# A change to a kernel

A Trainium2 kernel in raw Bass. Each change is traced through the code before it is run; then its result is given, and at the end why.

## The inputs

From the reference program:

~~~python
kernel_name = 'mk_gnn_ffn_d2_gnn_r32_921f54'
~~~

The reference program's inputs, by name, type and shape:

~~~text
x: float32 [3125, 256]
src: int32 [50000]
dst: int32 [50000]
edge_type_8: int32 [50000]
node_type_4: int32 [3125]
L0_gnn_W_qkv: float32 [256, 768]
L0_gnn_b_qkv: float32 [768]
L0_gnn_W_out: float32 [256, 256]
L0_gnn_b_out: float32 [256]
L0_ffn_gamma: float32 [256]
L0_ffn_beta: float32 [256]
L0_ffn_Wr: float32 [256, 8]
L0_ffn_br: float32 [8]
L0_ffn_W1: float32 [8, 256, 512]
L0_ffn_b1: float32 [8, 512]
L0_ffn_W2: float32 [8, 512, 256]
L0_ffn_b2: float32 [8, 256]
L1_gnn_k_linears: float32 [4, 256, 256]
L1_gnn_q_linears: float32 [4, 256, 256]
L1_gnn_v_linears: float32 [4, 256, 256]
L1_gnn_a_linears: float32 [4, 256, 256]
L1_gnn_relation_att: float32 [8, 4, 64, 64]
L1_gnn_relation_msg: float32 [8, 4, 64, 64]
L1_gnn_relation_pri: float32 [8, 4]
L1_gnn_skip: float32 [4]
L1_ffn_W_gat: float32 [256, 16]
L1_ffn_att_src: float32 [4, 4]
L1_ffn_att_dst: float32 [4, 4]
L1_ffn_b_gat: float32 [16]
L1_ffn_ln_gamma: float32 [16]
L1_ffn_ln_beta: float32 [16]
L1_ffn_W1: float32 [4, 256, 512]
L1_ffn_b1: float32 [4, 512]
L1_ffn_W2: float32 [4, 512, 256]
L1_ffn_b2: float32 [4, 256]
L1_ffn_edge_index: int32 [2, 32768]
~~~

## The kernel

This version passes the check below. Parts that the changes do not touch are left out, as marked.

~~~python
from contextlib import ExitStack, contextmanager
import numpy as np
import concourse.bass as bass
from concourse import mybir
P = 128
N, D = 3125, 256
NT = 25
NP = NT * P
GROUP = 5
E0 = 50000
ET = 392
ETP = 400
# ... lines 13 to 17 left out
Q = 4
S = U // Q
# ... lines 20 to 22 left out
H = 8
# ... lines 24 to 30 left out
    def __init__(self, eng, sem, start=0, base=None):
        self.eng, self.sem, self.n, self.base = eng, sem, start, base
# ... lines 33 to 45 left out
    def sem(self, name):
        self.nsem += 1
        self.sems.append(self.nc.alloc_semaphore(name=f"{name}_{self.nsem}"))
        return self.sems[-1]
# ... lines 50 to 56 left out
    def sb(self, ctx, name, shape, dt=F32):
        self.nsem += 1
        return ctx.enter_context(self.nc.sbuf_tensor(f"{name}_{self.nsem}", shape, dt))
# ... lines 60 to 64 left out
def bc(ap, shape):
    return ap.to_broadcast(list(shape))
# ... lines 67 to 71 left out
    k.ident = k.sb(ctx, "ident", [P, P])
# ... lines 73 to 78 left out
    k.mean = k.sb(ctx, "mean", [P, NT])
    k.rstd = k.sb(ctx, "rstd", [P, NT])
# ... lines 81 to 106 left out
    k.ntype = k.sb(ctx, "ntype", [P, NP])
# ... lines 108 to 131 left out
        pt = [k.ps(c, f"pt{i}") for i in range(4)]
        s_load, s_gload, s_const, s_v, s_cnt, s_rec, s_recd = [k.sem(x) for x in
            ("loaded", "gate_loaded", "const_done", "dve", "counts_summed", "rec_ready", "rec_stored")]
        s_step, s_got, s_tr, s_loc, s_locd = [k.sem(x) for x in ("steps_ready", "got", "turned", "loc_ready", "loc_stored")]
# ... lines 136 to 272 left out
def tile_of(t3, t, n=1):
    return t3[:, bass.ds(t, n), :].rearrange("p a b -> p (a b)")
def held(j):
    return 0 if j == 0 else 1
# ... lines 277 to 281 left out
        xn = k.sb(c, "xn", [P, GROUP, D])
        xt = k.sb(c, "xt", [P, GROUP, 2, P])
        stage = k.sb(c, "stage", [P, GROUP, 2 * D])
        pt = [k.ps(c, f"pt{i}") for i in range(2)]
        pa = [k.ps(c, f"pa{i}") for i in range(2)]
        pb = [k.ps(c, f"pb{i}") for i in range(2)]
        s_w, s_xn, s_tr, s_xt, s_mm, s_out = [k.sem(x) for x in
            ("w_loaded", "xn_ready", "turned", "xt_ready", "qkv_ready", "staged")]
# ... lines 290 to 307 left out
                def norm(i, j, first):
                    t = i * GROUP + j
                    if not first:
                        e.wait_ge(s_tr, t - GROUP + 1)
                    e.tensor_scalar(xn[:, j, :], tile_of(k.x, t), k.mean[:, bass.ds(t, 1)],
                                    k.rstd[:, bass.ds(t, 1)], ALU.subtract, ALU.mult).then_inc(s_xn, 1)
# ... lines 314 to 322 left out
                def turn(i, first):
                    for j in range(GROUP):
                        norm(i, j, first)
                    for j in range(GROUP):
                        emit(i, j, first)
# ... lines 328 to 332 left out
                def turn(i, first):
                    for j in range(GROUP):
                        t = i * GROUP + j
                        a.wait_ge(s_tr, t + 1)
                        if not first:
                            a.wait_ge(s_mm, t - GROUP + 1)
                        a.activation(xt[:, j, :, :], pt[j % 2][:, 0:256].rearrange("p (c n) -> p c n", c=2),
                                     ACT.Copy).then_inc(s_xt, 1)
# ... lines 341 to 346 left out
                def turn(i, first):
                    for j in range(GROUP):
                        t = i * GROUP + j
                        pe.wait_ge(s_xn, t + 1)
                        if not first or j >= 2:
                            pe.wait_ge(s_xt, t - held(j))
                        for c_ in range(2):
                            ins = pe.transpose(pt[j % 2][:, c_ * P:(c_ + 1) * P], xn[:, j, c_ * P:(c_ + 1) * P],
                                               k.ident[:, :])
                        ins.then_inc(s_tr, 1)
                    for j in range(GROUP):
                        t = i * GROUP + j
                        pe.wait_ge(s_xt, t + 1)
                        if not first or j >= 2:
                            pe.wait_ge(s_out, t - held(j))
                        for half, (out, lo, hi) in enumerate(((pb[j % 2][:, 0:256], 0, 256), (pa[j % 2][:, :], 256, 768))):
                            for c_ in range(2):
                                ins = pe.matmul(out, xt[:, j, c_, :], w[:, c_, lo:hi], start=(c_ == 0), stop=(c_ == 1))
                        ins.then_inc(s_mm, 1)
# ... lines 366 to 385 left out
        pq = [k.ps(c, f"pq{i}", [P, Q * D]) for i in range(2)]
        s_first, s_idx, s_hot, s_q, s_prod, s_part, s_add, s_let = [k.sem(x) for x in
            ("score_first", "idx_ready", "hot_ready", "q_picked", "product", "part_ready", "added", "fetch_let")]
# ... lines 389 to 458 left out
                def turn(i, first):
                    tiles = load(i * U)
                    for j in range(S):
                        n = i * S + j
                        pick(n, j, i)
                        if not first or j >= 1:
                            multiply(n - 1, (j - 1) % S, i + (1 if j else 0))
                        if not first or j >= 2:
                            add(n - 2, j % 2, tiles[j * Q:j * Q + Q])
                        if not first or j >= 1:
                            reduce(n - 1, (j - 1) % S)
# ... lines 470 to 480 left out
def softmax_numerators(k, score, ex, scale, vv, idx, v_d, v_idx, v_rows):
    nc, io = k.nc, k.io
    L = CG * P
    with ExitStack() as c:
# ... lines 485 to 498 left out
        pt = [k.ps(c, f"pt{i}") for i in range(7)]
# ... lines 500 to 503 left out
        s_dif, s_ex, s_exd, s_got, s_b, s_bk = [k.sem(x) for x in
# ... lines 505 to 610 left out
def edge_messages(k, ex, acc, vv, idx, v_d, v_idx, v_rows, heads):
# ... lines 612 to 614 left out
    with ExitStack() as c:
# ... lines 616 to 619 left out
        s_gap, s_first, s_idx, s_msg, s_exc, s_pick, s_mm, s_acc, s_let = [k.sem(x) for x in
            ("gap_ready", "msg_first", "idx_ready", "msg_ready", "ex_ready", "pick_ready", "summed", "added", "fetch_let")]
        s_g = [k.sem(f"rows_in{b}") for b in range(S)]
        with k.block() as block:
# ... lines 624 to 634 left out
            def _(a):
                with a.Fori(0, TURNS) as i:
                    for j in range(S):
                        n, b = i * S + j, j % 2
                        a.wait_ge(s_pick, n + 1)
                        for r in range(Q):
                            ins = a.activation(gap[:, b, r, :], k.iota[:, :], ACT.Abs,
                                               bias=k.step_neg[:, bass.ds(n * Q + r, 1)])
# ... lines 643 to 648 left out
            def _(e):
# ... lines 650 to 654 left out
                def make(n, j, i, first):
                    b = j % 2
                    e.wait_ge(s_mm, n + 1)
# ... lines 658 to 665 left out
                def next_indices(n, j):
                    e.wait_ge(s_msg, n + 1)
                    e.tensor_copy(idx[:, j, :], v_idx[:, bass.ds(n * Q + S * Q, Q)]).then_inc(s_idx, 1)
                def adds(n, b, node):
                    e.wait_ge(s_mm, n + 3)
                    for r in range(Q):
                        e.wait_ge(s_acc, n * Q + r + 1)
                        to = acc[:, bass.ds(node[r], 1), :].rearrange("p a w -> p (a w)")
                        e.tensor_tensor(to, to, pm[b * Q + r][:, 0:W], ALU.add).then_inc(s_acc, 1)
                def turn(i, first):
                    node = load(i * U + (LAG - Q))
                    for j in range(S):
                        n = i * S + j
                        make(n, j, i, first)
                        if not first or j:
                            adds(n - 1, (j - 1) % 2, node[j * Q:j * Q + Q])
                        next_indices(n, j)
                load = registers(k, e, k.step_block, NT - 1, "node")
                turn(0, True)
                with e.Fori(1, TURNS) as i:
# ... lines 686 to 690 left out
            def _(pe):
                def turn(i, first):
                    for j in range(S):
                        n, b = i * S + j, j % 2
                        pe.wait_ge(s_pick, n + 3)
                        pe.wait_ge(s_exc, n + 1)
                        pe.wait_ge(s_msg, n + 1)
                        if not first or j >= 2:
                            pe.wait_ge(s_acc, n * Q - (Q - 1))
                        for r in range(Q):
                            ins = pe.matmul(pm[b * Q + r][:, 0:W], pick[:, b, r, :], msg[:, b, r, :], start=True,
                                            stop=True)
                        ins.then_inc(s_mm, 1)
                turn(0, True)
                with pe.Fori(1, TURNS) as i:
                    turn(i, False)
def reciprocal_sums(k, e, s_v, acc, rden):
    done = Chain(e, s_v)
    done(e.tensor_scalar(rden[:, :, :], acc[:, :, D:], 1e-30, None, ALU.max))
    done(e.reciprocal(rden[:, :, :], rden[:, :, :]))
def finish0(k, acc):
    nc, io = k.nc, k.io
    with ExitStack() as c:
        w = k.sb(c, "wout", [P, 2, D])
        b = k.sb(c, "bout", [P, D])
        rden = k.sb(c, "rden", [P, NT, H])
        hn = k.sb(c, "hn", [P, GROUP, D])
        xn = k.sb(c, "xn", [P, GROUP, D])
        xt = k.sb(c, "xt", [P, GROUP, 2, P])
        pt = [k.ps(c, f"pt{i}") for i in range(2)]
        py = [k.ps(c, f"py{i}") for i in range(2)]
        neg = k.sb(c, "neg", [P, NP // 4], BF)
        s_neg, s_cleared = k.sem("neg_ready"), k.sem("mask_cleared")
        s_w, s_v, s_a, s_b, s_hn, s_tr, s_xt, s_mm, s_y, s_x = [k.sem(x) for x in
            ("w_loaded", "dve", "normed", "scaled", "h_ready", "turned", "xt_ready", "product", "biased", "x_ready")]
        with k.block() as block:
            @block.sync
            def _(sp):
# ... lines 729 to 732 left out
                for t in range(NT):
                    sp.dma_start(clear[t], bc(neg[:, :].unsqueeze(1), (P, 4, NP // 4))).then_inc(s_cleared, 16)
                sp.wait_ge(s_cleared, 16 * NT)
            @block.vector
            def _(e):
# ... lines 738 to 766 stand in the diff
                def turn(i, first):
                    for j in range(GROUP):
                        t = i * GROUP + j
                        a.wait_ge(s_tr, t + 1)
                        if not first:
                            a.wait_ge(s_mm, t - GROUP + 1)
                        a.activation(xt[:, j, :, :], pt[j % 2][:, 0:256].rearrange("p (c n) -> p c n", c=2),
                                     ACT.Copy).then_inc(s_xt, 1)
                turn(0, True)
                with a.Fori(1, NT // GROUP) as i:
                    turn(i, False)
# ... lines 778 to 804 stand in the diff
    with k.block() as block:
        @block.vector
        def _(e):
            with e.Fori(0, NT // GROUP) as i:
                for j in range(GROUP):
                    t = i * GROUP + j
                    e.tensor_scalar(tile_of(out, t), tile_of(x, t), k.mean[:, bass.ds(t, 1)],
                                    k.rstd[:, bass.ds(t, 1)], ALU.subtract, ALU.mult).then_inc(s_v, 1)
            e.wait_ge(s_v, NT)
def columns(k, x, xnt, router, w_router, R, affine):
    nc, io = k.nc, k.io
    with ExitStack() as c:
        wr = k.sb(c, "wr", [P, 2, R])
        gb = k.sb(c, "gb", [P, 2, 2])
        xn = k.sb(c, "xn", [P, GROUP, D])
# ... lines 820 to 827 stand in the diff
            def _(sp):
                sp.dma_start(wr[:, :, :], io[w_router].rearrange("(c p) n -> p c n", p=P)).then_inc(s_w, 16)
                if affine:
                    for n, name in enumerate(affine):
# ... lines 832 to 852 stand in the diff
                def turn(i, first):
                    for j in range(GROUP):
                        t = i * GROUP + j
# ... lines 856 to 869 stand in the diff
                    turn(i, False)
# ... lines 871 to 888 stand in the diff
                        for h in range(2):
# ... lines 890 to 898 stand in the diff
        b = k.sb(c, "b", [P, E])
        work = k.sb(c, "work", [P, NT, E])
# ... lines 901 to 905 left out
        s_b, s_v, s_d, s_e = [k.sem(x) for x in ("b_loaded", "dve", "gap_ready", "exp_ready")]
        wide = lambda a: bc(a[:, :].unsqueeze(2), (P, NT, E))
        iota = bc(k.iota[:, 0:E].unsqueeze(1), (P, NT, E))
        with k.block() as block:
            if b_router:
                @block.sync
                def _(sp):
                    sp.dma_start(b[:, :], row_bc(io[b_router], P)).then_inc(s_b, 16)
            @block.vector
            def _(e):
                done = Chain(e, s_v)
                if b_router:
                    e.wait_ge(s_b, 16)
                    done(e.tensor_tensor(score[:, :, :], score[:, :, :], bc(b[:, :].unsqueeze(1), (P, NT, E)), ALU.add))
                done(e.tensor_copy(work[:, :, :], score[:, :, :]))
                for n in range(2):
# ... lines 922 to 925 left out
                    done(e.tensor_tensor(one[n][:, :, :], cand[:, :, :], wide(pick), ALU.is_equal))
# ... lines 927 to 929 left out
                done(e.tensor_tensor(m[1][:, :], m[1][:, :], m[0][:, :], ALU.subtract))
# ... lines 931 to 942 left out
def mark_mask(k, block, c):
# ... lines 944 to 947 left out
    def _(g):
# ... lines 949 to 958 left out
        with g.Fori(0, GT // 2 - 1) as i:
            for b in range(2):
                g.wait_ge(s_mark, i * 32 + 16 * b + 16)
                scatter(1 - b)
                g.tensor_copy(idx[:, b:b + 1], k.mask_pos[:, bass.ds(i * 2 + b + 2, 1)]).then_inc(s_i, 1)
# ... lines 964 to 967 left out
def experts(k, xnt, gate, E):
# ... lines 969 to 972 left out
    with ExitStack() as c:
# ... lines 974 to 980 left out
        py = [k.ps(c, f"py{i}") for i in range(2)]
        s_w, s_h, s_g, s_y, s_b, s_x = [k.sem(x) for x in
            ("w_loaded", "hidden", "gelu_ready", "product", "biased", "x_ready")]
        with k.block() as block:
# ... lines 985 to 993 left out
            def _(pe):
                pe.wait_ge(s_w, 64)
                def hidden(i, n, first):
                    if not first:
                        pe.wait_ge(s_g, i * E + n - 1)
                    for f in range(FC):
                        for h in range(2):
                            ins = pe.matmul(ph[n % 2][:, f * P:(f + 1) * P], w1[:, n, h, f * P:(f + 1) * P],
                                            xnt[:, h, bass.ds(i * P, P)], start=(h == 0), stop=(h == 1))
                    ins.then_inc(s_h, 1)
                def output(i, n, first):
                    pe.wait_ge(s_g, i * E + n + 1)
                    if not first:
                        pe.wait_ge(s_b, i * E + n - 1)
# ... lines 1008 to 1011 left out
                def turn(i, first):
                    hidden(i, 0, first)
                    for n in range(E):
                        if n + 1 < E:
                            hidden(i, n + 1, first and n + 1 < 2)
                        output(i, n, first and n < 2)
                turn(0, True)
                with pe.Fori(1, NT) as i:
                    turn(i, False)
            @block.scalar
            def _(a):
                a.wait_ge(s_w, 64)
                def turn(i, first):
                    for n in range(E):
                        a.wait_ge(s_h, i * E + n + 1)
                        if not (first and n < 2):
                            a.wait_ge(s_y, i * E + n - 1)
                        for f in range(FC):
                            ins = a.activation(ht[:, n % 2, f, :], ph[n % 2][:, f * P:(f + 1) * P], ACT.Gelu,
                                               bias=b1s[:, n, f:f + 1])
                        ins.then_inc(s_g, 1)
                turn(0, True)
                with a.Fori(1, NT) as i:
                    turn(i, False)
            @block.vector
            def _(e):
                e.wait_ge(s_w, 64)
                e.sem_inc(s_x, 1)
                with e.Fori(0, NT) as i:
                    for n in range(E):
                        e.wait_ge(s_y, i * E + n + 1)
                        e.tensor_tensor(y[:, n % 2, :], py[n % 2][:, 0:D], b2s[:, n, :], ALU.add).then_inc(s_b, 1)
                        e.wait_ge(s_b, i * E + n + 1)
                        e.wait_ge(s_x, i * E + n + 1)
                        e.scalar_tensor_tensor(tile_of(k.x, i), y[:, n % 2, :],
                                               tile_of(gate, i)[:, n:n + 1], tile_of(k.x, i),
                                               ALU.mult, ALU.add).then_inc(s_x, 1)
                e.wait_ge(s_x, NT * E + 1)
def project1(k, qres):
    nc, io = k.nc, k.io
    T, R = 4, 8
    with ExitStack() as c:
        w = k.sb(c, "wkvq", [P, 3, T, 2, D])
# ... lines 1055 to 1061 stand in the diff
        pk = k.ps(c, "pk")
        pq = k.ps(c, "pq")
        po = [k.ps(c, f"po{i}") for i in range(4)]
        s_w, s_blk, s_v, s_xn, s_tr, s_xm, s_kv, s_q, s_kvt, s_qs = [k.sem(x) for x in
            ("w_loaded", "rel_loaded", "dve", "xn_ready", "turned", "masked", "kv_ready", "q_ready",
             "kvt_ready", "q_kept")]
        s_o, s_od, s_oa, s_rel = [k.sem(x) for x in ("out_ready", "out_kept_dve", "out_kept_act", "rel_scaled")]
        s_st = [k.sem(f"stored{j}") for j in range(2)]
        kv_to = [x.rearrange("(t p r) d -> p t (r d)", p=P, r=R) for x in (k.kr_d, k.vr_d)]
        with k.block() as block:
            @block.sync
            def _(sp):
                for n, name in enumerate(("k_linears", "v_linears", "q_linears")):
                    sp.dma_start(w[:, n, :, :, :], io[name].rearrange("t (c p) o -> p t c o", p=P)).then_inc(s_w, 16)
                sp.dma_start(pri[:, :, :].rearrange("p r h -> p (r h)"), row_bc(io["pri"], P)).then_inc(s_w, 16)
                for n, name in enumerate(("att_t", "msg")):
# ... lines 1078 to 1080 left out
                def turn(i, first):
                    for j in range(GROUP):
                        t = i * GROUP + j
                        sp.wait_ge(s_od, (t + 1) * 4)
                        sp.wait_ge(s_oa, (t + 1) * 4)
                        for n in range(2):
                            sp.dma_start(kv_to[n][:, bass.ds(t, 1), :].rearrange("p a f -> p (a f)"),
                                         stage[:, j % 2, n, :, :].rearrange("p r d -> p (r d)")
                                         ).then_inc(s_st[j % 2], 16)
                with sp.Fori(0, NT // GROUP) as i:
# ... lines 1091 to 1093 left out
            def free_stage(eng, i, j, first):
                uses = (3, 2)[j % 2]
                if not first or j >= 2:
# ... lines 1097 to 1103 stand in the diff
            @block.vector
            def _(e):
                done = Chain(e, s_v)
                e.wait_ge(s_w, 64)
                e.wait_ge(s_blk, 16 * 8)
                done(e.tensor_scalar(pri[:, :, :], pri[:, :, :], 0.125, None, ALU.mult))
                for h in range(4):
                    o = (h % 2) * 64
# ... lines 1112 to 1142 stand in the diff
                    for j in range(GROUP):
                        t = i * GROUP + j
                        free_stage(a, i, j, first)
                        a.wait_ge(s_kv, t + 1)
                        a.activation(kvt[:, j % 2, :, :], pk[:, :].rearrange("p (m n) -> p m n", m=4),
                                     ACT.Copy).then_inc(s_kvt, 1)
                        a.wait_ge(s_q, t + 1)
                        a.activation(tile_of(qres, t), pq[:, 0:D], ACT.Copy).then_inc(s_qs, 1)
                        for m in range(1, 8, 2):
                            a.wait_ge(s_o, t * 8 + m + 1)
                            a.activation(stage_head(j, m), po[m % 4][:, :].rearrange("p (r d) -> p r d", r=R),
                                         ACT.Copy).then_inc(s_oa, 1)
                turn(0, True)
                with a.Fori(1, NT // GROUP) as i:
                    turn(i, False)
            @block.tensor
# ... lines 1159 to 1166 stand in the diff
                    for h in range(2):
# ... lines 1168 to 1179 stand in the diff
                            pe.wait_ge(s_qs, t)
                        for m in range(4):
                            for n in range(T):
# ... lines 1183 to 1210 stand in the diff
    with ExitStack() as c:
        w = k.sb(c, "wa", [P, T, 2, D])
        skip = k.sb(c, "skip", [P, T])
        rden = k.sb(c, "rden", [P, NT, H])
        hn = k.sb(c, "hn", [P, GROUP, D])
        xm = k.sb(c, "xm", [P, GROUP, T, 2, P])
        pt = [k.ps(c, f"pt{i}") for i in range(2)]
        py = [k.ps(c, f"py{i}") for i in range(2)]
        s_w, s_v, s_sig, s_wr, s_hn, s_tr, s_xm, s_mm, s_x = [k.sem(x) for x in
            ("w_loaded", "dve", "sigmoid", "w_ready", "h_ready", "turned", "masked", "product", "x_ready")]
        with k.block() as block:
# ... lines 1222 to 1230 left out
            def _(e):
                done = Chain(e, s_v)
                reciprocal_sums(k, e, k.sem("sums"), acc, rden)
                e.wait_ge(s_w, 32)
                e.wait_ge(s_sig, 1)
# ... lines 1236 to 1283 stand in the diff
                        for n in range(T):
                            for h in range(2):
# ... lines 1286 to 1294 stand in the diff
    nc, io = k.nc, k.io
    E, F = 4, 512
    FC = F // P
    B = 8
    with ExitStack() as c:
# ... lines 1300 to 1303 left out
        mask = k.sb(c, "mask", [P, 2, NP], BF)
# ... lines 1305 to 1314 left out
        pt = [k.ps(c, f"pt{i}") for i in range(4)]
        ph = [k.ps(c, f"ph{i}") for i in range(2)]
        py = [k.ps(c, f"py{i}") for i in range(2)]
        s_w, s_v, s_t, s_tk, s_row, s_all, s_mx, s_cp = [k.sem(x) for x in
            ("w_loaded", "dve", "turned", "row_kept", "row_ready", "row_spread", "maxima", "maxima_kept")]
# ... lines 1320 to 1334 left out
        with k.block() as block:
            @block.sync
            def _(sp):
# ... lines 1338 to 1341 left out
                for j in range(2):
                    sp.dma_start(mask[:, j, :], rows[:, j, :]).then_inc(s_m[j], 16)
# ... lines 1344 to 1362 left out
            def _(g):
# ... lines 1364 to 1366 left out
                def fetch(n, b, i):
                    g.wait_ge(s_rk, n + 1)
                    g.tensor_copy(idx[:, b, :], k.gpair[:, bass.ds(n * B, B), 1]).then_inc(s_idx, 1)
# ... lines 1370 to 1375 left out
                def keep(n, b, turns):
                    g.wait_ge(s_rows[b], turns * (16 * B))
                    g.tensor_copy(rs_all[:, bass.ds(n * B, B), :], rs[:, b, :, :]).then_inc(s_rk, 1)
# ... lines 1379 to 1431 left out
            def _(a):
# ... lines 1433 to 1442 left out
                def gelu(m, b, n):
                    a.wait_ge(s_h, m + 1)
                    a.wait_ge(s_y, m + 1)
                    for f in range(FC):
                        ins = a.activation(ht[:, b, f, :], ph[b][:, f * P:(f + 1) * P], ACT.Gelu,
                                           bias=b1s[:, n, f:f + 1])
                    ins.then_inc(s_g, 1)
                def keep(m, b, uses, n, t):
                    a.wait_ge(s_y, m + 3)
                    a.wait_ge(s_st[b], uses * 16 + 16)
                    a.activation(y[:, b, :], py[b][:, 0:D], ACT.Copy).then_inc(s_yk, 1)
                    a.wait_ge(s_yk, m + 3)
                    a.dma_start(y_to[n][:, bass.ds(t, 1), :].rearrange("p a d -> p (a d)"), y[:, b, :]
                                ).then_inc(s_st[b], 16)
# ... lines 1457 to 1503 left out
def gate_sums(k, gs, gd, rs_all, yall, score):
# ... lines 1505 to 1507 left out
    with ExitStack() as c:
# ... lines 1509 to 1525 left out
        s_w, s_first, s_idx, s_v, s_e, s_ex, s_hot, s_mm, s_own, s_ownx, s_var, s_std = [k.sem(x) for x in
# ... lines 1527 to 1673 left out
    s_x, s_o = [k.sem(f"x_ready{g}") for g in range(NT // GROUP)], k.sem("stored")
    s_scaled = k.sem("scaled")
# ... lines 1676 to 1743 left out
    heads, rows, scale = ((8, NP, 32 ** -0.5), (4, NP * 8, 1.0))[layer]
# ... lines 1745 to 1748 left out
        acc = k.sb(c, "acc", [P, NT, D + H])
# ... lines 1750 to 1764 left out
        xnt = k.sb(c, "xnt", [P, 2, NP])
# ... lines 1766 to 1768 left out
                xn = k.sb(c3, "xn", [P, NT, D])
# ... lines 1770 to 1783 left out
            xnt = k.sb(c2, "xnt", [P, 2, NP])
# ... lines 1785 to 1805 left out
    last = NP - 1
# ... lines 1807 to 1818 left out
        "ntype": pad(node_type_4, NP, 0), "gsrc_t": tiles(g[0], 16), "gdst_t": tiles(g[1], 16),
# ... lines 1820 to 1845 left out
~~~

## The check

Each version is built for the chip and then run in the instruction-level simulator with its race detector on. The run must end, and the outputs must be finite and agree with the reference within bounds. A version can fail by a data race, a semaphore race, a deadlock, NaN or inf, wrong values, a read of memory that it has not written, or a refusal by the build. The simulator fills memory that was never written with NaN and refuses most reads of bytes that still belong to an earlier tile.

## Change 1, to the kernel above

~~~diff
--- before.py
+++ after.py
@@ -738,29 +738,34 @@
                 e.memset(neg[:, :], -BIG).then_inc(s_neg, 1)
                 e.wait_ge(s_w, 32)
                 reciprocal_sums(k, e, s_v, acc, rden)
-                def turn(i, first):
+                def scaled(t, j, first):
+                    if not first:
+                        e.wait_ge(s_tr, t - GROUP + 1)
+                        e.wait_ge(s_x, t - GROUP + 1)
+                    e.tensor_scalar(xn[:, j, :], tile_of(k.x, t), k.mean[:, bass.ds(t, 1)],
+                                    k.rstd[:, bass.ds(t, 1)], ALU.subtract, ALU.mult).then_inc(s_a, 1)
+                    e.tensor_tensor(hn[:, j, :].rearrange("p (d h) -> p h d", h=H),
+                                    tile_of(acc, t)[:, 0:D].rearrange("p (h d) -> p h d", h=H),
+                                    bc(tile_of(rden, t).unsqueeze(2), (P, H, D // H)), ALU.mult).then_inc(s_b, 1)
+                    e.wait_ge(s_a, t + 1)
+                    e.wait_ge(s_b, t + 1)
+                    e.tensor_tensor(hn[:, j, :], hn[:, j, :], xn[:, j, :], ALU.add).then_inc(s_hn, 1)
+                def turn(i, first, last):
                     for j in range(GROUP):
                         t = i * GROUP + j
-                        if not first:
-                            e.wait_ge(s_tr, t - GROUP + 1)
-                        e.tensor_scalar(xn[:, j, :], tile_of(k.x, t), k.mean[:, bass.ds(t, 1)],
-                                        k.rstd[:, bass.ds(t, 1)], ALU.subtract, ALU.mult).then_inc(s_a, 1)
-                        e.tensor_tensor(hn[:, j, :].rearrange("p (d h) -> p h d", h=H),
-                                        tile_of(acc, t)[:, 0:D].rearrange("p (h d) -> p h d", h=H),
-                                        bc(tile_of(rden, t).unsqueeze(2), (P, H, D // H)), ALU.mult).then_inc(s_b, 1)
-                        e.wait_ge(s_a, t + 1)
-                        e.wait_ge(s_b, t + 1)
-                        e.tensor_tensor(hn[:, j, :], hn[:, j, :], xn[:, j, :], ALU.add).then_inc(s_hn, 1)
-                    for j in range(GROUP):
-                        t = i * GROUP + j
+                        if not last or j + 3 < GROUP:
+                            scaled(t + 3, (j + 3) % GROUP, first and j + 3 < GROUP)
                         e.wait_ge(s_mm, t + 1)
+                        e.wait_ge(s_hn, t + 1)
                         e.tensor_tensor(xn[:, j, :], py[j % 2][:, 0:D], b[:, :], ALU.add).then_inc(s_y, 1)
                         e.wait_ge(s_y, t + 1)
                         e.tensor_tensor(tile_of(k.x, t), tile_of(k.x, t), xn[:, j, :], ALU.add).then_inc(s_x, 1)
-                turn(0, True)
-                with e.Fori(1, NT // GROUP) as i:
-                    e.wait_ge(s_x, i * GROUP)
-                    turn(i, False)
+                for j in range(3):
+                    scaled(j, j, True)
+                turn(0, True, False)
+                with e.Fori(1, NT // GROUP - 1) as i:
+                    turn(i, False, False)
+                turn(NT // GROUP - 1, False, True)
                 e.wait_ge(s_x, NT)
             @block.scalar
             def _(a):
@@ -778,27 +783,30 @@
             @block.tensor
             def _(pe):
                 pe.wait_ge(s_w, 32)
-                def turn(i, first):
+                def turned(t, j, first):
+                    pe.wait_ge(s_hn, t + 1)
+                    if not first or j >= 2:
+                        pe.wait_ge(s_xt, t - held(j))
+                    for h in range(2):
+                        ins = pe.transpose(pt[j % 2][:, h * P:(h + 1) * P], hn[:, j, h * P:(h + 1) * P],
+                                           k.ident[:, :])
+                    ins.then_inc(s_tr, 1)
+                def turn(i, first, last):
                     for j in range(GROUP):
                         t = i * GROUP + j
-                        pe.wait_ge(s_hn, t + 1)
-                        if not first or j >= 2:
-                            pe.wait_ge(s_xt, t - held(j))
-                        for h in range(2):
-                            ins = pe.transpose(pt[j % 2][:, h * P:(h + 1) * P], hn[:, j, h * P:(h + 1) * P],
-                                               k.ident[:, :])
-                        ins.then_inc(s_tr, 1)
-                    for j in range(GROUP):
-                        t = i * GROUP + j
+                        if not last or j + 1 < GROUP:
+                            turned(t + 1, (j + 1) % GROUP, first and j + 1 < GROUP)
                         pe.wait_ge(s_xt, t + 1)
                         if not first or j >= 2:
                             pe.wait_ge(s_y, t - held(j))
                         for h in range(2):
                             ins = pe.matmul(py[j % 2][:, 0:D], xt[:, j, h, :], w[:, h, :], start=(h == 0), stop=(h == 1))
                         ins.then_inc(s_mm, 1)
-                turn(0, True)
-                with pe.Fori(1, NT // GROUP) as i:
-                    turn(i, False)
+                turned(0, 0, True)
+                turn(0, True, False)
+                with pe.Fori(1, NT // GROUP - 1) as i:
+                    turn(i, False, False)
+                turn(NT // GROUP - 1, False, True)
 def normalize(k, x, out):
     nc = k.nc
     s_v = k.sem("normed")
@@ -820,8 +828,8 @@
         xt = k.sb(c, "xt", [P, GROUP, 2, P])
         pt = [k.ps(c, f"pt{i}") for i in range(2)]
         pr = [k.ps(c, f"pr{i}") for i in range(2)]
-        s_w, s_xn, s_tr, s_xt, s_mm, s_r, s_cp = [k.sem(x) for x in
-            ("w_loaded", "xn_ready", "turned", "xt_ready", "routed", "router_kept", "xt_kept")]
+        s_w, s_xn, s_tr, s_xt, s_mm, s_r, s_xk = [k.sem(x) for x in
+            ("w_loaded", "xn_ready", "turned", "xt_ready", "routed", "router_kept", "xnt_kept")]
         n_w = 1 + 2 * bool(affine)
         with k.block() as block:
             @block.sync
@@ -832,21 +840,32 @@
                         sp.dma_start(gb[:, n, :], io[name].rearrange("p c -> p c")).then_inc(s_w, 16)
             @block.vector
             def _(e):
-                def turn(i, first):
+                def norm(t, j, first):
+                    if not first:
+                        e.wait_ge(s_tr, t - GROUP + 1)
+                    e.tensor_scalar(xn[:, j, :], tile_of(x, t), k.mean[:, bass.ds(t, 1)],
+                                    k.rstd[:, bass.ds(t, 1)], ALU.subtract, ALU.mult).then_inc(s_xn, 1)
+                def keep(t, j):
+                    e.wait_ge(s_xt, t + 1)
+                    e.tensor_copy(xnt[:, :, bass.ds(t * P, P)], xt[:, j, :, :]).then_inc(s_xk, 1)
+                def turn(i, first, last):
                     for j in range(GROUP):
                         t = i * GROUP + j
-                        if not first:
-                            e.wait_ge(s_tr, t - GROUP + 1)
-                        e.tensor_scalar(xn[:, j, :], tile_of(x, t), k.mean[:, bass.ds(t, 1)],
-                                        k.rstd[:, bass.ds(t, 1)], ALU.subtract, ALU.mult).then_inc(s_xn, 1)
-                    for j in range(GROUP):
-                        t = i * GROUP + j
+                        if not last or j + 1 < GROUP:
+                            keep(t + 1, (j + 1) % GROUP)
+                        if not last or j + 3 < GROUP:
+                            norm(t + 3, (j + 3) % GROUP, first and j + 3 < GROUP)
                         e.wait_ge(s_mm, t + 1)
                         e.tensor_copy(tile_of(router, t), pr[j % 2][:, 0:R]).then_inc(s_r, 1)
-                turn(0, True)
-                with e.Fori(1, NT // GROUP) as i:
-                    turn(i, False)
+                for j in range(3):
+                    norm(j, j, True)
+                keep(0, 0)
+                turn(0, True, False)
+                with e.Fori(1, NT // GROUP - 1) as i:
+                    turn(i, False, False)
+                turn(NT // GROUP - 1, False, True)
                 e.wait_ge(s_r, NT)
+                e.wait_ge(s_xk, NT)
             @block.scalar
             def _(a):
                 a.wait_ge(s_w, 16 * n_w)
@@ -856,14 +875,14 @@
                         a.wait_ge(s_tr, t + 1)
                         if not first:
                             a.wait_ge(s_mm, t - GROUP + 1)
+                            a.wait_ge(s_xk, t - GROUP + 1)
                         for h in range(2):
                             src = pt[j % 2][:, h * P:(h + 1) * P]
-                            for n, to in enumerate((xt[:, j, h, :], xnt[:, h, bass.ds(t * P, P)])):
-                                if affine:
-                                    ins = a.activation(to, src, ACT.Identity, bias=gb[:, 1, h:h + 1],
-                                                       scale=gb[:, 0, h:h + 1])
-                                else:
-                                    ins = a.activation(to, src, ACT.Copy)
+                            if affine:
+                                ins = a.activation(xt[:, j, h, :], src, ACT.Identity, bias=gb[:, 1, h:h + 1],
+                                                   scale=gb[:, 0, h:h + 1])
+                            else:
+                                ins = a.activation(xt[:, j, h, :], src, ACT.Copy)
                         ins.then_inc(s_xt, 1)
                 turn(0, True)
                 with a.Fori(1, NT // GROUP) as i:
@@ -871,18 +890,19 @@
             @block.tensor
             def _(pe):
                 pe.wait_ge(s_w, 16 * n_w)
-                def turn(i, first):
+                def turned(t, j, first):
+                    pe.wait_ge(s_xn, t + 1)
+                    if not first or j >= 2:
+                        pe.wait_ge(s_xt, t - held(j))
+                    for h in range(2):
+                        ins = pe.transpose(pt[j % 2][:, h * P:(h + 1) * P], xn[:, j, h * P:(h + 1) * P],
+                                           k.ident[:, :])
+                    ins.then_inc(s_tr, 1)
+                def turn(i, first, last):
                     for j in range(GROUP):
                         t = i * GROUP + j
-                        pe.wait_ge(s_xn, t + 1)
-                        if not first or j >= 2:
-                            pe.wait_ge(s_xt, t - held(j))
-                        for h in range(2):
-                            ins = pe.transpose(pt[j % 2][:, h * P:(h + 1) * P], xn[:, j, h * P:(h + 1) * P],
-                                               k.ident[:, :])
-                        ins.then_inc(s_tr, 1)
-                    for j in range(GROUP):
-                        t = i * GROUP + j
+                        if not last or j + 1 < GROUP:
+                            turned(t + 1, (j + 1) % GROUP, first and j + 1 < GROUP)
                         pe.wait_ge(s_xt, t + 1)
                         if not first or j >= 2:
                             pe.wait_ge(s_r, t - held(j))
@@ -890,9 +910,11 @@
                             ins = pe.matmul(pr[j % 2][:, 0:R], xt[:, j, h, :], wr[:, h, :], start=(h == 0),
                                             stop=(h == 1))
                         ins.then_inc(s_mm, 1)
-                turn(0, True)
-                with pe.Fori(1, NT // GROUP) as i:
-                    turn(i, False)
+                turned(0, 0, True)
+                turn(0, True, False)
+                with pe.Fori(1, NT // GROUP - 1) as i:
+                    turn(i, False, False)
+                turn(NT // GROUP - 1, False, True)
 def top2_gates(k, score, gate, E, b_router=None):
     nc, io = k.nc, k.io
     with ExitStack() as c:
@@ -1055,7 +1077,7 @@
         rel = k.sb(c, "rel", [P, 2, 2, R, 64])
         pri = k.sb(c, "pri", [P, R, 4])
         xn = k.sb(c, "xn", [P, GROUP, D])
-        xm = k.sb(c, "xm", [P, 2, T, 2, P])
+        xm = k.sb(c, "xm", [P, GROUP, T, 2, P])
         kvt = k.sb(c, "kvt", [P, 2, 4, P])
         stage = k.sb(c, "stage", [P, 2, 2, R, D])
         pt = [k.ps(c, f"pt{i}") for i in range(2)]
@@ -1097,7 +1119,7 @@
                     eng.wait_ge(s_st[j % 2], i * (32 * uses) + 32 * (j // 2))
             def mask(e, j, t, n):
                 return e.scalar_tensor_tensor(
-                    xm[:, j % 2, n, :, :], bc(k.ntype[:, bass.ds(t * P, P)].unsqueeze(1), (P, 2, P)), float(n),
+                    xm[:, j, n, :, :], bc(k.ntype[:, bass.ds(t * P, P)].unsqueeze(1), (P, 2, P)), float(n),
                     pt[j % 2][:, 0:2 * P].rearrange("p (c n) -> p c n", c=2), ALU.is_equal, ALU.mult)
             def stage_head(j, m):
                 return stage[:, j % 2, m // 4, :, (m % 4) * 64:(m % 4 + 1) * 64]
@@ -1112,31 +1134,36 @@
                     blk = rel[o:o + 64, 0, h // 2, :, :]
                     done(e.tensor_tensor(blk, blk, bc(pri[o:o + 64, :, h:h + 1], (64, R, 64)), ALU.mult))
                 e.sem_inc(s_rel, 1)
-                def norm(i, j, first):
-                    t = i * GROUP + j
+                def norm(t, j, first):
                     if not first:
                         e.wait_ge(s_tr, t - GROUP + 1)
                     e.tensor_scalar(xn[:, j, :], tile_of(k.x, t), k.mean[:, bass.ds(t, 1)],
                                     k.rstd[:, bass.ds(t, 1)], ALU.subtract, ALU.mult).then_inc(s_xn, 1)
-                def turn(i, first):
-                    for j in range(GROUP):
-                        norm(i, j, first)
+                def masks(t, j, first):
+                    e.wait_ge(s_tr, t + 1)
+                    if not first:
+                        e.wait_ge(s_q, t - GROUP + 1)
+                    for n in range(T):
+                        mask(e, j, t, n).then_inc(s_xm, 1)
+                def turn(i, first, last):
                     for j in range(GROUP):
                         t = i * GROUP + j
-                        e.wait_ge(s_tr, t + 1)
-                        if not first or j >= 2:
-                            e.wait_ge(s_q, t - held(j))
-                        for n in range(T):
-                            ins = mask(e, j, t, n)
-                            ins.then_inc(s_xm, 1)
+                        if not last or j + 1 < GROUP:
+                            masks(t + 1, (j + 1) % GROUP, first and j + 1 < GROUP)
+                        if not last or j + 3 < GROUP:
+                            norm(t + 3, (j + 3) % GROUP, first and j + 3 < GROUP)
                         free_stage(e, i, j, first)
                         for m in range(0, 8, 2):
                             e.wait_ge(s_o, t * 8 + m + 1)
                             e.tensor_copy(stage_head(j, m), po[m % 4][:, :].rearrange("p (r d) -> p r d", r=R)
                                           ).then_inc(s_od, 1)
-                turn(0, True)
-                with e.Fori(1, NT // GROUP) as i:
-                    turn(i, False)
+                for j in range(3):
+                    norm(j, j, True)
+                masks(0, 0, True)
+                turn(0, True, False)
+                with e.Fori(1, NT // GROUP - 1) as i:
+                    turn(i, False, False)
+                turn(NT // GROUP - 1, False, True)
             @block.scalar
             def _(a):
                 def turn(i, first):
@@ -1159,8 +1186,7 @@
             def _(pe):
                 pe.wait_ge(s_w, 64)
                 pe.wait_ge(s_rel, 1)
-                def turned(i, j, first):
-                    t = i * GROUP + j
+                def turned(t, j, first):
                     pe.wait_ge(s_xn, t + 1)
                     if not first or j >= 2:
                         pe.wait_ge(s_xm, (t - held(j)) * T)
@@ -1168,12 +1194,11 @@
                         ins = pe.transpose(pt[j % 2][:, h * P:(h + 1) * P], xn[:, j, h * P:(h + 1) * P],
                                            k.ident[:, :])
                     ins.then_inc(s_tr, 1)
-                def turn(i, first):
-                    turned(i, 0, first)
+                def turn(i, first, last):
                     for j in range(GROUP):
                         t = i * GROUP + j
-                        if j + 1 < GROUP:
-                            turned(i, j + 1, first)
+                        if not last or j + 1 < GROUP:
+                            turned(t + 1, (j + 1) % GROUP, first and j + 1 < GROUP)
                         pe.wait_ge(s_xm, (t + 1) * T)
                         if not first or j:
                             pe.wait_ge(s_kvt, t)
@@ -1183,28 +1208,28 @@
                                 for h in range(2):
                                     ins = pe.matmul(pk[:, m * P:(m + 1) * P],
                                                     w[:, m // 2, n, h, (m % 2) * P:(m % 2 + 1) * P],
-                                                    xm[:, j % 2, n, h, :], start=(n == 0 and h == 0),
+                                                    xm[:, j, n, h, :], start=(n == 0 and h == 0),
                                                     stop=(n == T - 1 and h == 1))
                         ins.then_inc(s_kv, 1)
                         for n in range(T):
                             for h in range(2):
-                                ins = pe.matmul(pq[:, 0:D], xm[:, j % 2, n, h, :], w[:, 2, n, h, :],
+                                ins = pe.matmul(pq[:, 0:D], xm[:, j, n, h, :], w[:, 2, n, h, :],
                                                 start=(n == 0 and h == 0), stop=(n == T - 1 and h == 1))
                         ins.then_inc(s_q, 1)
                         pe.wait_ge(s_kvt, t + 1)
                         for m in range(8):
-                            mine = s_od if m % 2 == 0 else s_oa
-                            if m >= 4:
-                                pe.wait_ge(mine, t * 4 + m // 2 - 1)
-                            elif not first or j:
-                                pe.wait_ge(mine, t * 4 - 1 + m // 2)
+                            if m % 2 == 0 and (m >= 4 or not first or j):
+                                for kept in (s_od, s_oa):
+                                    pe.wait_ge(kept, t * 4 - 1 + m // 2)
                             mine = slice((m % 2) * 64, (m % 2 + 1) * 64)
                             pe.matmul(po[m % 4][:, :], kvt[mine, j % 2, m // 2, :],
                                       rel[mine, m // 4, m // 2 % 2, :, :].rearrange("p r d -> p (r d)"),
                                       start=True, stop=True).then_inc(s_o, 1)
-                turn(0, True)
-                with pe.Fori(1, NT // GROUP) as i:
-                    turn(i, False)
+                turned(0, 0, True)
+                turn(0, True, False)
+                with pe.Fori(1, NT // GROUP - 1) as i:
+                    turn(i, False, False)
+                turn(NT // GROUP - 1, False, True)
 def finish1(k, acc):
     nc, io = k.nc, k.io
     T = 4
@@ -1236,48 +1261,55 @@
                 for n in range(T):
                     done(e.tensor_scalar(w[:, n, :, :], w[:, n, :, :], skip[:, n:n + 1], None, ALU.mult))
                 e.sem_inc(s_wr, 1)
-                def turn(i, first):
+                def scaled(t, j, first):
+                    if not first:
+                        e.wait_ge(s_tr, t - GROUP + 1)
+                    e.tensor_tensor(hn[:, j, :].rearrange("p (h d) -> p h d", h=4),
+                                    tile_of(acc, t)[:, 0:D].rearrange("p (h d) -> p h d", h=4),
+                                    bc(tile_of(rden, t)[:, 0:4].unsqueeze(2), (P, 4, D // 4)),
+                                    ALU.mult).then_inc(s_hn, 1)
+                def masks(t, j, first):
+                    e.wait_ge(s_tr, t + 1)
+                    if not first:
+                        e.wait_ge(s_mm, t - GROUP + 1)
+                    for n in range(T):
+                        e.scalar_tensor_tensor(
+                            xm[:, j, n, :, :], bc(k.ntype[:, bass.ds(t * P, P)].unsqueeze(1), (P, 2, P)), float(n),
+                            pt[j % 2][:, 0:2 * P].rearrange("p (c n) -> p c n", c=2), ALU.is_equal,
+                            ALU.mult).then_inc(s_xm, 1)
+                def turn(i, first, last):
                     for j in range(GROUP):
                         t = i * GROUP + j
-                        if not first:
-                            e.wait_ge(s_tr, t - GROUP + 1)
-                        e.tensor_tensor(hn[:, j, :].rearrange("p (h d) -> p h d", h=4),
-                                        tile_of(acc, t)[:, 0:D].rearrange("p (h d) -> p h d", h=4),
-                                        bc(tile_of(rden, t)[:, 0:4].unsqueeze(2), (P, 4, D // 4)),
-                                        ALU.mult).then_inc(s_hn, 1)
-                    for j in range(GROUP):
-                        t = i * GROUP + j
-                        e.wait_ge(s_tr, t + 1)
-                        if not first:
-                            e.wait_ge(s_mm, t - GROUP + 1)
-                        for n in range(T):
-                            e.scalar_tensor_tensor(
-                                xm[:, j, n, :, :], bc(k.ntype[:, bass.ds(t * P, P)].unsqueeze(1), (P, 2, P)), float(n),
-                                pt[j % 2][:, 0:2 * P].rearrange("p (c n) -> p c n", c=2), ALU.is_equal,
-                                ALU.mult).then_inc(s_xm, 1)
-                    for j in range(GROUP):
-                        t = i * GROUP + j
+                        if not last or j + 1 < GROUP:
+                            masks(t + 1, (j + 1) % GROUP, first and j + 1 < GROUP)
+                        if not last or j + 3 < GROUP:
+                            scaled(t + 3, (j + 3) % GROUP, first and j + 3 < GROUP)
                         e.wait_ge(s_mm, t + 1)
                         e.tensor_tensor(tile_of(k.x, t), tile_of(k.x, t), py[j % 2][:, 0:D], ALU.add).then_inc(s_x, 1)
-                turn(0, True)
-                with e.Fori(1, NT // GROUP) as i:
-                    turn(i, False)
+                for j in range(3):
+                    scaled(j, j, True)
+                masks(0, 0, True)
+                turn(0, True, False)
+                with e.Fori(1, NT // GROUP - 1) as i:
+                    turn(i, False, False)
+                turn(NT // GROUP - 1, False, True)
                 e.wait_ge(s_x, NT)
             @block.tensor
             def _(pe):
                 pe.wait_ge(s_wr, 1)
-                def turn(i, first):
+                def turned(t, j, first):
+                    pe.wait_ge(s_hn, t + 1)
+                    if not first or j >= 2:
+                        pe.wait_ge(s_xm, (t - held(j)) * T)
+                    for h in range(2):
+                        ins = pe.transpose(pt[j % 2][:, h * P:(h + 1) * P], hn[:, j, h * P:(h + 1) * P],
+                                           k.ident[:, :])
+                    ins.then_inc(s_tr, 1)
+                def turn(i, first, last):
                     for j in range(GROUP):
                         t = i * GROUP + j
-                        pe.wait_ge(s_hn, t + 1)
-                        if not first or j >= 2:
-                            pe.wait_ge(s_xm, (t - held(j)) * T)
-                        for h in range(2):
-                            ins = pe.transpose(pt[j % 2][:, h * P:(h + 1) * P], hn[:, j, h * P:(h + 1) * P],
-                                               k.ident[:, :])
-                        ins.then_inc(s_tr, 1)
-                    for j in range(GROUP):
-                        t = i * GROUP + j
+                        if not last or j + 1 < GROUP:
+                            turned(t + 1, (j + 1) % GROUP, first and j + 1 < GROUP)
                         pe.wait_ge(s_xm, (t + 1) * T)
                         if not first or j >= 2:
                             pe.wait_ge(s_x, t - held(j))
@@ -1286,9 +1318,11 @@
                                 ins = pe.matmul(py[j % 2][:, 0:D], xm[:, j, n, h, :], w[:, n, h, :],
                                                 start=(n == 0 and h == 0), stop=(n == T - 1 and h == 1))
                         ins.then_inc(s_mm, 1)
-                turn(0, True)
-                with pe.Fori(1, NT // GROUP) as i:
-                    turn(i, False)
+                turned(0, 0, True)
+                turn(0, True, False)
+                with pe.Fori(1, NT // GROUP - 1) as i:
+                    turn(i, False, False)
+                turn(NT // GROUP - 1, False, True)
 def leaky(e, done, out, x):
     done(e.scalar_tensor_tensor(out, x, 0.2, x, ALU.mult, ALU.max))
 def gate_tables(k, h16, gs, gd, rs_all, xnt):
~~~

### Trace

1. Hunks in order.
   - `finish0` vector: `scaled` runs three tiles ahead; `hn`, `xn` (5 slots), `s_tr`, `s_x`, `s_a`, `s_b`, `s_hn`, `s_mm`, `s_y`.
   - `finish0` tensor: `turned` runs one tile ahead; `pt`, `py`, `s_xt`.
   - `columns`: `s_cp` becomes `s_xk`; the vector engine gets `norm` ahead by 3 and a new `keep` copying `xt` to `xnt`; scalar drops its `xnt` writes and waits `s_xk`; tensor `turned` is ahead by 1.
   - `project1`: `xm` goes from 2 to `GROUP` slots; `norm` ahead by 3, `masks` ahead by 1; tensor `turned` crosses groups; the `po` waits are regrouped.
   - `finish1`: `scaled` ahead by 3, `masks` ahead by 1, `turned` ahead by 1.

2. Loop cover. NT // GROUP = 5, so each pipelined body has `turn(0, True, False)`, `Fori(1, 4)` and `turn(4, False, True)`. A lag-3 producer makes tiles 0, 1, 2 in the prologue, then t + 3 per step. In the last turn j = 0, 1 give tiles 23, 24 and j = 2 stops. A lag-1 producer makes 0 first, then t + 1, with j = 3 giving 24. The slot `(j + 3) % GROUP` equals (t + 3) mod 5. Every tile is made once, and no index passes 24.

3. `finish0` vector slots. Does `scaled(t + 3)` overwrite a live slot? It takes the slot of tile t - 2. Its waits become `s_tr >= t - 1` and `s_x >= t - 1`, so transpose t - 2 and the last read of `xn` by tile t - 2 are complete. First case: i = 0, j = 2 makes tile 5 with `first` False, waiting for 1 and 1. Both come from tile 0, whose `s_x` increment was issued at j = 0. Middle: t = 12 makes tile 15, waiting for 11 each; tile 10 is finished. The reuse of `xn[:, j, :]` for the bias sum waits `s_hn >= t + 1`, so the read by the add into `hn` is over. The in-place add on `hn` waits `s_a` and `s_b`. `k.x` of tile t + 3 is read before its own update, and that update follows a wait on `s_hn` that follows `s_a`. The removed `e.wait_ge(s_x, i * GROUP)` covered this same `xn` reuse, which the new wait covers per tile.

4. `finish0` tensor. `turned(t + 1)` waits `s_hn >= t + 2`, and tile t + 1 was scaled two steps earlier. For `pt`: tile 5 (j = 0) shares `pt[0]` with tile 4, and held(0) = 0 gives `s_xt >= 5`, tile 4 read. Tile 6 in `pt[1]` waits 5, covering tile 3, its last user. Tile 7 waits 6, covering tile 5. `py` uses `s_y >= t - held(j)` in the same way. Can this cycle? PE at turn t needs ACT tile t, which needs `s_tr >= t + 1` (already issued) and `s_mm >= t - 4`. Matmul t needs at most bias t - 1, which the vector engine issues in its turn t - 1, before anything of turn t. The chain always goes to an earlier step, so no cycle.

5. `columns`, new copy. `keep(t + 1)` waits `s_xt >= t + 2`; that increment sits on the second activation. The Trainium skill's PSUM page calls the ScalarE queue strict FIFO, and the increment is attached to an engine instruction, so the first half precedes it. Who stops ACT overwriting `xt`? `a.wait_ge(s_xk, t - GROUP + 1)` together with `s_mm`: at tile 5 both need 1, the copy and matmul of tile 0. Shapes agree: `xnt[:, :, ds(t*P, P)]` is [P, 2, P] and `xt[:, j, :, :]` is [P, 2, P]. Both are SBUF and fp32 by the printed default of `sb`. `xnt` is fully written by 25 copies, and `e.wait_ge(s_xk, NT)` ends the body.

6. `columns`, deadlock. Vector turn t blocks at `keep(t + 1)` before issuing router copy t. Does transpose t + 1 depend on router copy t? PE issues `turned(t + 1)` before matmul t; preceding it is matmul t - 1, which needs `s_r >= t - 1` at the tightest, router copy t - 2. `turned(t + 1)` needs `s_xn >= t + 2`, norm t + 1, made in vector turn t - 2 or the prologue. ACT tile t + 1 needs `s_mm >= t - 3` and `s_xk >= t - 3`, both old. Prologue: norms 0 to 2, then `keep(0, 0)` needs ACT tile 0, which needs transpose 0 only. At t = 4, `turned(5, 0)` needs `s_xt >= 5`, ACT tile 4, with no newer dependency. Closed. `s_cp` appears in no printed line of the body, so removing the name is harmless.

7. `project1` slots. `masks(t)` writes `xm[:, j]` after `s_q >= t - 4`: query matmuls of tile t - 5 complete, and key/value matmuls precede them on PE, where matmuls complete in program order. Tile 5 waits 1. Matmuls read `xm[:, j, n, h, :]` with the same index. `turned(t + 1)` waits `s_xm >= (t + 1 - held) * 4`; tile 5 waits 20, all masks of tile 4, the last `pt[0]` reader. Tile 6 waits 20 and needs tile 3's masks.

8. `project1` output banks. DVE copies even m, ACT odd m, four each per tile. At m = 0 both counts must be 4t - 1: the third copy of tile t - 1, m = 4 and m = 5, which are the last users of `po[0]` and `po[1]`. At m = 2 both are 4t, freeing `po[2]` and `po[3]`. At m = 4 both are 4t + 1, the copies of m = 0 and m = 1; at m = 6, 4t + 2. The odd matmul follows with its bank already covered. Could the pair wait stall? At m = 4 ACT must have copied m = 1, whose matmul is issued. At t = 0, m < 4 skips the wait on fresh banks. Each bank always receives the same row half (m parity equals bank parity), so the row-tile warning about two TensorE writes does not arise.

9. `project1` deadlock. Vector turn t blocks at `masks(t + 1)` on `s_tr >= t + 2`. PE must finish turn t - 1, whose m = 6 wait needs copies of that tile, issued in vector turn t - 1 and by ACT. Then `turned(t + 1)` needs norm t + 1 and at most masks t, both earlier. `free_stage` with i = 4 as an integer gives the same counts, and the store queue needs only `s_od` and `s_oa` of earlier tiles. No cycle.

10. `project1` space. `xm` grows by 3 * 4 * 2 * 128 * 4 = 12288 bytes. Locals printed: `w` 24576, `rel` 8192, `pri` 128, `xn` 5120, `xm` 20480, `kvt` 4096, `stage` 32768, together 95360. `k.x` at fp32 would add 25600, `acc`, of which `qres` is a slice, 26400, `ntype` 12800, for about 160 KB (decimal). Other live tensors stand in left-out lines, so the total cannot be formed; this leaves a residual risk against the roughly 208 KiB usable.

11. `finish1`. `scaled(t + 3)` waits `s_tr >= t - 1`, freeing the `hn` slot of t - 2. `masks(t + 1)` waits `s_mm >= t - 3`, freeing the `xm` slot of t - 4. `turned` guards `pt` by `s_xm`, as in step 7. Matmul t waits `s_x >= t - held(j)`, at tightest the update of t - 1, issued in vector turn t - 1. The prologue `masks(0, 0)` needs PE past `s_wr`, which `e.sem_inc(s_wr, 1)` gives earlier. Closed.

12. Weighing. Every moved access closes, and no wait uses increments from two engines. The riskiest new access is the `xt` to `xnt` copy against ACT's rewrite, closed by `a.wait_ge(s_xk, t - GROUP + 1)`. The open item is the unseen SBUF total in `project1`. The forecast is a pass.

Verdict before the run: it passes the check (chance of passing: 87 in 100).

### Result

The version passed the check.

## Why change 1 passed

A near version failed with a data race:

~~~text
PsumBankConflict: PSUM bank conflict (core 0): Activation READ(pt0_215) and the earlier DVE READ(pt0_215) both use PSUM bank 0, partitions 0-31, and nothing orders them: the earlier instruction is DVE instruction #2058 and engine Activation is only synchronized with DVE instructions through #2054.
[cut]
~~~

From that version to this one:

~~~diff
--- before.py
+++ after.py
@@ -847,13 +847,6 @@
                                     k.rstd[:, bass.ds(t, 1)], ALU.subtract, ALU.mult).then_inc(s_xn, 1)
                 def keep(t, j):
-                    e.wait_ge(s_tr, t + 1)
-                    to, src = xnt[:, :, bass.ds(t * P, P)], pt[j % 2][:, 0:2 * P].rearrange("p (c n) -> p c n", c=2)
-                    if affine:
-                        for h in range(2):
-                            ins = e.tensor_scalar(to[:, h, :], src[:, h, :], gb[:, 0, h:h + 1], gb[:, 1, h:h + 1],
-                                                  ALU.mult, ALU.add)
-                        ins.then_inc(s_xk, 1)
-                    else:
-                        e.tensor_copy(to, src).then_inc(s_xk, 1)
+                    e.wait_ge(s_xt, t + 1)
+                    e.tensor_copy(xnt[:, :, bass.ds(t * P, P)], xt[:, j, :, :]).then_inc(s_xk, 1)
                 def turn(i, first, last):
                     for j in range(GROUP):
@@ -865,5 +858,4 @@
                         e.wait_ge(s_mm, t + 1)
                         e.tensor_copy(tile_of(router, t), pr[j % 2][:, 0:R]).then_inc(s_r, 1)
-                e.wait_ge(s_w, 16 * n_w)
                 for j in range(3):
                     norm(j, j, True)
@@ -884,4 +876,5 @@
                         if not first:
                             a.wait_ge(s_mm, t - GROUP + 1)
+                            a.wait_ge(s_xk, t - GROUP + 1)
                         for h in range(2):
                             src = pt[j % 2][:, h * P:(h + 1) * P]
@@ -901,6 +894,5 @@
                     pe.wait_ge(s_xn, t + 1)
                     if not first or j >= 2:
-                        for kept in (s_xt, s_xk):
-                            pe.wait_ge(kept, t - held(j))
+                        pe.wait_ge(s_xt, t - held(j))
                     for h in range(2):
                         ins = pe.transpose(pt[j % 2][:, h * P:(h + 1) * P], xn[:, j, h * P:(h + 1) * P],
~~~

In `columns`, `xnt` could have been filled by a second reader of the transpose bank. The near version did that: `keep` waited only `s_tr >= t + 1` and read `pt[j % 2]` on the Vector engine, while the Scalar engine, after the same `a.wait_ge(s_tr, t + 1)`, read the same bank into `xt`. Neither waited for the other. The message reports `Activation READ(pt0_215)` against an earlier `DVE READ(pt0_215)`, Activation being synchronized only through #2054 and the read being #2058. `pt0_215` is likely this phase's `pt[0]`. The PE waits on `s_xt` and `s_xk` only protected the next transpose.

The rule comes from the message and from the PSUM page of the Trainium skill: two engines may not touch one bank and quadrant at once, read against read included. On trn2 that raised the collision error in 20 of 20 executes.

Here only the Scalar engine reads `pt`. `e.wait_ge(s_xt, t + 1)` holds the Vector engine until `xt` is written, and `e.tensor_copy(xnt[:, :, bass.ds(t * P, P)], xt[:, j, :, :])` reads SBUF. The later rewrite of `xt` is held by `a.wait_ge(s_xk, t - GROUP + 1)`, and PE's reuse of `pt` by `s_xt` alone.

The trace in hindsight. The forecast was right. Step 5 decided it: the copy starts after `s_xt >= t + 2` and reads SBUF, and `s_xk` guards the rewrite of `xt`. The recounts of slots, `po` counts and bytes hold; One gap: no step asked which engines read `pt` in `columns`, or closed PE's `s_xt` wait there; steps 4, 7 and 11 closed the wait that guards `pt` only for `finish0`, `project1` and `finish1`. Step 10 rested on left-out lines for the SBUF total; the pass settles that doubt, as the build accepted the kernel.

To carry over. When a copy out of a transpose bank moves to another engine, list every engine that reads the bank after the same semaphore, since two unordered reads of one PSUM bank and quadrant already conflict. If the copy reads the SBUF result instead, check a wait for its write and a wait before its rewrite.
